# A change to a kernel

A Trainium2 kernel in raw Bass. Each change is traced through the code before it is run; then its result is given, and at the end why.

## The inputs

From the reference program:

~~~python
kernel_name = 'mk_seq_preln_d1_jaxref_r4_1eb070'
_drawn_inputs = setup_inputs
def setup_inputs(seed: int=0):
    np.random.seed(seed)
    _w = jnp.asarray
    def _L0_attn_setup():
        import jax, jax.numpy as jnp
        import numpy as np
        import math
        B, N, E, D = (4, 2048, 256, 64)
        key = jax.random.key(seed)
        kx, kq, kk, kv, ko = jax.random.split(key, 5)
        x = jax.random.normal(kx, (B, N, E), dtype=jnp.float32)
        wq = jnp.sign(jax.random.normal(kq, (D, E), dtype=jnp.float32)) / math.sqrt(E)
        wk = jnp.sign(jax.random.normal(kk, (D, E), dtype=jnp.float32)) / math.sqrt(E)
        wv = jnp.sign(jax.random.normal(kv, (D, E), dtype=jnp.float32)) / math.sqrt(E)
        wo = jnp.sign(jax.random.normal(ko, (E, D), dtype=jnp.float32)) / math.sqrt(D)
        return {'x': x, 'wq': wq, 'wk': wk, 'wv': wv, 'wo': wo}
    _L0_attn_in = _L0_attn_setup()
    def _L0_ffn_setup():
        import jax, jax.numpy as jnp
        import numpy as np
        from jax import lax
        H = 256
        E = 8
        E_MLP = E - 4
        TOP_K = 2
        I = 128
        KC = 4
        SHARED_SCALE = 1.0
        key = jax.random.key(seed)
        ks = jax.random.split(key, 8)
        B, S = (4, 1024)
        s_h = 1.0 / np.sqrt(H)
        s_i = 1.0 / np.sqrt(I)
        return {'hidden_states': jax.random.normal(ks[0], (B, S, H), dtype=jnp.float32), 'Wr': jax.random.normal(ks[1], (H, E), dtype=jnp.float32) * s_h, 'router_bias': jnp.zeros((E,), dtype=jnp.float32), 'Wg': jax.random.normal(ks[2], (E_MLP, H, I), dtype=jnp.float32) * s_h, 'Wu': jax.random.normal(ks[3], (E_MLP, H, I), dtype=jnp.float32) * s_h, 'Wd': jax.random.normal(ks[4], (E_MLP, I, H), dtype=jnp.float32) * s_i, 'conv_w': jax.random.normal(ks[5], (KC, 1, H), dtype=jnp.float32) * (1.0 / np.sqrt(KC)), 'conv_b': jnp.zeros((H,), dtype=jnp.float32)}
    _L0_ffn_in = _L0_ffn_setup()
    _d = {'L0_attn_x': _L0_attn_in['x'], 'L0_attn_wq': _L0_attn_in['wq'], 'L0_attn_wk': _L0_attn_in['wk'], 'L0_attn_wv': _L0_attn_in['wv'], 'L0_attn_wo': _L0_attn_in['wo'], 'L0_ffn_Wr': _L0_ffn_in['Wr'], 'L0_ffn_router_bias': _L0_ffn_in['router_bias'], 'L0_ffn_Wg': _L0_ffn_in['Wg'], 'L0_ffn_Wu': _L0_ffn_in['Wu'], 'L0_ffn_Wd': _L0_ffn_in['Wd'], 'L0_ffn_conv_w': _L0_ffn_in['conv_w'], 'L0_ffn_conv_b': _L0_ffn_in['conv_b']}
    _x0 = _d['L0_attn_x']
    _d['L0_attn_x'] = jax.random.normal(jax.random.fold_in(jax.random.key(seed), 1), (8, 2048, 256), dtype=_x0.dtype)
    del _x0
    return _d
def setup_inputs(seed=0):
    import zlib
    import numpy as np
    out = dict(_drawn_inputs(seed))
    spreads = {'L0_ffn_router_bias': (0.0, 0.8), 'L0_ffn_conv_b': (0.0, 0.8)}
    factors = {'L0_ffn_Wr': 8.0,
     'L0_ffn_Wg': 8.0,
     'L0_ffn_Wu': 8.0,
     'L0_ffn_Wd': 8.0,
     'L0_ffn_conv_w': 8.0}
    for name, (base, spread) in spreads.items():
        noise = np.random.default_rng([zlib.crc32(name.encode()), seed]).standard_normal(out[name].shape)
        drawn = base * np.exp(spread * noise) if base else spread * noise
        out[name] = jnp.asarray(drawn.astype(out[name].dtype))
    for name, factor in factors.items():
        out[name] = (out[name] * factor).astype(out[name].dtype)
    return out
~~~

## The kernel

This version passes the check below. Parts that the changes do not touch are left out, as marked.

~~~python
import math
from contextlib import ExitStack
import concourse.bass as bass
from concourse import mybir
F32 = mybir.dt.float32
F32R = mybir.dt.float32r
U32 = mybir.dt.uint32
ALU = mybir.AluOpType
ACT = mybir.ActivationFunctionType
AXX = mybir.AxisListType.X
P = 128
LAG = {"I": -1, "L": 0, "A": 1, "Q": 2, "X": 4, "B": 5, "R": 6, "C": 7, "Y": 8}
UNROLL = 4
HEAD = 7
EPS_LN = 1e-5
EPS_W = 1e-9
ABSENT = -3.0e38
TAKEN = -2.0e38
LEAST = 2.0 ** -100
class Step:
    def __init__(self, r, s, groups):
        self.r, self.s, self.groups = r, s, groups
    def on(self, stage):
        return 0 <= UNROLL * self.r + self.s - LAG[stage] < self.groups
    def was_on(self, stage):
        return 0 <= UNROLL * self.r + self.s - 1 - LAG[stage] < self.groups
    def later(self, stage, n):
        return UNROLL * self.r + self.s - LAG[stage] >= n
    def first(self, stage):
        return (self.s - LAG[stage]) % UNROLL == 0
    def last(self, stage):
        return (self.s - LAG[stage]) % UNROLL == UNROLL - 1
    def group(self, stage):
        return UNROLL * self.r + (self.s - LAG[stage])
    def slot(self, stage, n):
        return (self.s - LAG[stage]) % n
    def before(self, stage, per=1, extra=0):
        n = UNROLL * self.r + self.s - LAG[stage]
        return per * min(max(n, 0), self.groups) + extra
    def uses(self, stage, n, per=1, extra=0):
        k = (self.s - LAG[stage]) // n
        return self.r * (UNROLL // n * per) + (k * per + extra)
    def chains(self, per=1, extra=0):
        k = (self.s - LAG["B"] - 1) // UNROLL + 1
        return per * min(max(self.r + k, 0), self.groups // UNROLL) + extra
    def chain(self):
        return self.first("B") and self.on("B")
    def drain(self):
        return self.on("C") and not self.on("A") and not self.chain()
def at(stage, group, groups):
    return Step(0, group + LAG[stage], groups)
GU_BANK = [k % 3 for k in range(8)]
def program(nc, x, wq, wkT, wvT, woT, wr, rbias, wg, wu, wd, convwb, cw_rows, out):
    T, H = x.shape
    D = wq.shape[0]
    NE = wr.shape[1]
    EM, _, I = wg.shape
    KC = convwb.shape[1] - 1
    HC = H // P
    TG = 4
    GT = TG * P
    NG = T // GT
    SCALE = math.sqrt(3.0 / D)
    assert D == 64 and I == P and HC == 2 and NG % UNROLL == 0
    ROUNDS = (NG + max(LAG.values())) // UNROLL
# ... lines 66 to 68 left out
    with ctx:
        def sb(name, shape, dt=F32):
            return ctx.enter_context(nc.sbuf_tensor(name, shape, dt))
        def bank(name):
            return ctx.enter_context(nc.psum_tensor(name, [P, 512], F32))
        def sem(name):
            return ctx.enter_context(nc.semaphore(name))
# ... lines 76 to 81 left out
        SQ = 32
# ... lines 83 to 118 left out
        PAD = KC - 1
        x2T = sb("x2T", [P, 2, HC, PAD + GT])
        x2T_hi = sb("x2T_hi", [P, 2, HC, GT], F32R)
        x2T_lo = sb("x2T_lo", [P, 2, HC, GT], F32R)
        turned = sb("turned", [SQ, P // SQ, TG, SQ])
        summed = sb("summed", [SQ, P // SQ, TG, NE])
# ... lines 125 to 163 left out
        ps_sh = [bank(f"ps_sh{k}") for k in range(2)]
# ... lines 165 to 176 left out
        stat1 = sem("stat1")
# ... lines 178 to 198 left out
        stat2 = sem("stat2")
# ... lines 200 to 205 left out
        x2T_ready = sem("x2T_ready")
        x2Thi_ready = sem("x2Thi_ready")
        x2Tlo_ready = sem("x2Tlo_ready")
# ... lines 209 to 211 left out
        turn_ready, sum_ready = sem("turn_ready"), sem("sum_ready")
        logits_loaded = sem("logits_loaded")
# ... lines 214 to 237 left out
        CT = HC * PAD
        N_CONST = 8
        N_LOADS = 6 + 2 * EM + 1
        RT = 9 + 2 * TG
        NSPLIT = 3
        def halved(st, extra=0):
            return max(st.before("A") - (HEAD - LAG["A"]), 0) + extra
        def xnT_slot(st, stage):
            return st.slot(stage, 2) if not st.later(stage, HEAD - LAG["A"] - 1) else 0
# ... lines 247 to 296 left out
            def body(st):
                if st.on("I"):
                    load_x(st)
                if st.on("Y"):
                    k = st.slot("Y", 4)
                    for h in range(2):
                        sp.wait_ge(out_ready, st.before("Y", 2, h + 1))
                        sp.dma_start(out_rows[:, bass.ds(st.group("Y") * TG + 2 * h, 2), :],
                                     acc[:, k, 2 * h:2 * h + 2]).then_inc(out_stored[k], 16)
                if st.on("R"):
                    move_logits(st)
                    spread_weights(st)
                if st.on("X"):
                    load_acc(st)
# ... lines 311 to 324 left out
        def _(pe):
# ... lines 326 to 427 left out
            def router(st):
                if st.before("R") == 0:
                    pe.wait_ge(wrlo_out, 1)
                b, q = ps_sh[0][0:SQ, :], st.slot("R", 2)
                pe.wait_ge(x2Tlo_ready, st.before("R", HC, 1))
                pe.wait_ge(x2Thi_ready, st.before("R", HC, HC))
                for c in range(HC):
                    nc.tensor.matmul(b, wr2[:, c], x2T_hi[:, q, c], start=(c == 0), stop=False,
                                     skip_group_check=True)
                for c in range(HC):
                    if c == 1:
                        pe.wait_ge(x2Tlo_ready, st.before("R", HC, HC))
                    last = nc.tensor.matmul(b, wr2[:, c], x2T_lo[:, q, c], start=False, stop=(c == HC - 1),
                                            skip_group_check=True)
# ... lines 442 to 463 left out
            def attention(st, h):
                if h == 0 and st.chain():
                    pe.wait_ge(flo_out, st.chains(1, 1))
                if st.before("B") == 1:
                    pe.wait_ge((x2Tlo_ready, turn_ready)[h], (HC, 1)[h])
                elif st.before("B") > 1 and h == 0:
                    pe.wait_ge(x2Tlo_ready, st.before("R", HC, HC))
                elif st.before("B") > 1:
                    pe.wait_ge(turn_ready, st.before("R", 1, 1))
                if h == 0:
                    pe.wait_ge(qhi_ready, st.before("B", 2, 2))
# ... lines 475 to 515 left out
            def head():
                b, r = at("B", 0, NG), at("R", 0, NG)
                pe.wait_ge(ident_ready, 1)
                gram_matrix(at("A", 0, NG))
                wq_transpose()
                for n in range(1, 4):
                    gram_matrix(at("A", n, NG))
                head_transpose(0)
                pe.wait_ge(w_loaded, 16 * N_LOADS)
                chain_gramT(b)
                chain_p1(b)
                chain_et(b)
                q_project(at("Q", 0, NG))
                pe.wait_ge(et_out, b.chains(2, 2))
                chain_f(b)
                attention(b, 0)
                attention(b, 1)
                head_transpose(1)
                gram_matrix(at("A", 4, NG))
                head_transpose(2)
                q_project(at("Q", 1, NG))
                x2_transpose(r, 0)
                x2_transpose(r, 1)
                gram_matrix(at("A", 5, NG))
                router(r)
                attention(at("B", 1, NG), 0)
                attention(at("B", 1, NG), 1)
                head_transpose(3)
                q_project(at("Q", 2, NG))
                head_transpose(4)
                q_project(at("Q", 3, NG))
                pe.wait_ge(wlo_ready, NSPLIT)
                gate_up(at("C", 0, NG), 0)
                gate_up(at("C", 0, NG), 1)
                q_project(at("Q", 4, NG))
                xn_transpose(at("A", 5, NG), 0)
                xn_transpose(at("A", 5, NG), 1)
# ... lines 553 to 617 left out
        def _(act):
            def copy(dst, src, scale=1.0):
                return nc.scalar.activation(dst, src, ACT.Copy, scale=scale)
            def silu(st, e):
                act.wait_ge(gu_done, st.before("C", 2 * EM, 2 * e + 1))
                if st.later("C", 1) or e > 1:
                    act.wait_ge(hid_ready, st.before("C", EM, e - 1))
                nc.scalar.activation(gate[:, e % 2], ps_gu[GU_BANK[2 * e]][:, :], ACT.Silu)\
                    .then_inc(gate_ready, 1)
            def hid_high(st, e):
                act.wait_ge(hid_ready, st.before("C", EM, e + 1))
                if st.later("C", 1) or e > 1:
                    act.wait_ge(down_done, st.before("C", EM, e - 1))
                copy(hid_hi[:, e % 2], hid[:, e % 2]).then_inc(hidhi_ready, 1)
            def x2T_out(st, c):
                act.wait_ge(x2T_done, st.before("R", HC, c + 1))
                q = st.slot("R", 2)
                if c == 0:
                    if st.later("R", 1):
                        act.wait_ge(halo_ready, st.before("R"))
                    if st.later("R", 2):
                        act.wait_ge(conv_ready, st.before("R", CT, -CT))
                        act.wait_ge(gu_done, st.before("R", 2 * EM, -2 * EM))
                copy(x2T[:, q, c, PAD:PAD + GT], ps_sh[c][:, :]).then_inc(x2T_ready, 1)
                copy(x2T_hi[:, q, c], ps_sh[c][:, :]).then_inc(x2Thi_ready, 1)
            def chain_copy(st, done, count, pairs, out_sem, scale=1.0):
                act.wait_ge(done, count)
                for dst, src in pairs:
                    copy(dst, src, scale).then_inc(out_sem, 1)
            def split_weights():
                act.wait_ge(w_loaded, 16 * N_LOADS)
                act.wait_ge(wr_zeroed, 1)
                copy(wr2[:, :, 0:NE], wr_sb[:, :, :]).then_inc(wrhi_out, 1)
                copy(wgu_hi[:, 0].rearrange("p e c i -> p (e c i)"), wg_st.rearrange("p e c i -> p (e c i)"))\
                    .then_inc(whi_ready, 1)
                copy(wgu_hi[:, 1].rearrange("p e c i -> p (e c i)"), wu_st.rearrange("p e c i -> p (e c i)"))\
                    .then_inc(whi_ready, 1)
                copy(wd_hi[:, :, :], wd_st).then_inc(whi_ready, 1)
            def wq_high():
                act.wait_ge(wqT_done, 1)
                copy(wq2[:, :, 0:D], ps_gu[0][:, 0:HC * D].rearrange("p (c d) -> p c d", c=HC)).then_inc(wqhi_out, 1)
            def q_high(st):
                act.wait_ge(q_done, st.before("Q", 1, 1))
                k = st.slot("Q", 4)
                if st.later("Q", 4):
                    act.wait_ge(attn_done, st.before("Q", 2, -6))
                copy(q1[:, k], ps_gu[2][:, :]).then_inc(qhi_ready, 1)
                act.wait_ge(qhi_ready, st.before("Q", 2, 1))
                copy(q2[D:P, k], q1[0:D, k].bitcast(F32)).then_inc(qhi_ready, 1)
            def xnT_high(st, c):
                act.wait_ge(xnT_done, st.before("A", HC, c + 1))
                copy(xnT_hi[:, xnT_slot(st, "A"), c], ps_sh[c][:, :]).then_inc(xnThi_ready, 1)
            def norm1(st):
                q, f = st.slot("L", 4), st.slot("L", 2)
                act.wait_ge(shift1_ready, st.before("L", 1, 1))
                if st.later("L", 4):
                    act.wait_ge(gram_done, st.before("L", 1, -3))
                    act.wait_ge(xnT_done, st.before("L", HC, -3 * HC))
                for t in range(TG):
                    nc.scalar.activation(xn[:, q, t], xa[:, q, t], ACT.Identity, bias=shift1[:, f, t:t + 1],
                                         scale=rstd1[:, f, t:t + 1]).then_inc(xn_ready, 1)
# ... lines 679 to 695 left out
            def gramT_copy(st):
                n = 2 if st.later("B", 1) else 1
                chain_copy(st, gramT_done, st.chains(1, 1),
                           [(gram[:, 4:4 + n], ps_gram[:, 0:n * P].rearrange("p (b n) -> p b n", b=n))], gramT_out)
            def p1_copy(st):
                chain_copy(st, p1_done, st.chains(1, 1),
                           [(p1[:, :, :], ps_gram[:, 0:HC * D].rearrange("p (c d) -> p c d", c=HC))], p1_out)
# ... lines 703 to 708 left out
            def halo(st):
                q = st.slot("R", 2)
                if st.later("R", 1):
                    act.wait_ge(x2T_ready, st.before("R", HC))
                if st.later("R", 2):
                    act.wait_ge(conv_ready, st.before("R", CT, -CT))
                if st.first("R"):
                    copy(x2T[:, q, :, 0:PAD], ident[:, 0:HC * PAD].rearrange("p (c n) -> p c n", c=HC), 0.0)\
                        .then_inc(halo_ready, 1)
                else:
                    copy(x2T[:, q, :, 0:PAD], x2T[:, 1 - q, :, GT:GT + PAD]).then_inc(halo_ready, 1)
            def score_size(st):
                act.wait_ge(logits_loaded, st.before("R", 64, 64))
                if st.later("R", 1):
                    act.wait_ge(cw_ready, st.before("R"))
                nc.scalar.activation(size[:, :], logits[:, :], ACT.Abs).then_inc(size_ready, 1)
                act.wait_ge(size_ready, st.before("R", 1, 1))
                nc.scalar.activation(mag[:, :], size[:, :], ACT.Identity, bias=least[:, :]).then_inc(mag_ready, 1)
            def score_dip(st):
                act.wait_ge(mag_ready, st.before("R", 1, 1))
                nc.scalar.activation(dip[:, :], mag[:, :], ACT.Silu, scale=-1.0).then_inc(dip_ready, 1)
            def conv_begin(st):
                q = st.slot("R", 2)
                act.wait_ge(x2T_ready, st.before("R", HC, HC))
                if st.later("R", 1):
                    act.wait_ge(conv_moved, st.before("R"))
                for c in range(HC):
                    nc.scalar.activation(conv[:, c], x2T[:, q, c, PAD:PAD + GT], ACT.Identity,
                                         bias=conv_w[:, c, KC:KC + 1], scale=conv_w[:, c, PAD:PAD + 1])\
                        .then_inc(tap_ready, 1)
            def xnT_head(n, c):
                act.wait_ge(xnT_done, n * HC + c + 1)
                copy(xnT_hi[:, n % 2, c], (ps_y, ps_gu)[n % 2][c][:, :]).then_inc(xnThi_ready, 1)
            def head():
                b, r = at("B", 0, NG), at("R", 0, NG)
                act.wait_ge(ident_ready, 1)
                nc.scalar.activation(spark[:, :], ident[0:1, 0:1], ACT.Silu)
                norm1(at("L", 0, NG))
                norm1(at("L", 1, NG))
                wq_high()
                norm1(at("L", 2, NG))
                norm1(at("L", 3, NG))
                split_weights()
                gram_copy(b)
                gramT_copy(b)
                p1_copy(b)
                et_copy(b)
                q_high(at("Q", 0, NG))
                f_copy(b)
                norm1(at("L", 4, NG))
                xnT_head(1, 0)
                xnT_head(1, 1)
                norm1(at("L", 5, NG))
                norm2(b)
                halo(r)
                x2T_out(r, 0)
                x2T_out(r, 1)
                xnT_head(2, 0)
                xnT_head(2, 1)
                q_high(at("Q", 1, NG))
                xnT_head(3, 0)
                xnT_head(3, 1)
                q_high(at("Q", 2, NG))
                score_size(r)
                score_dip(r)
                norm1(at("L", 6, NG))
                xnT_head(4, 0)
                xnT_head(4, 1)
                q_high(at("Q", 3, NG))
                norm2(at("B", 1, NG))
                conv_begin(r)
                q_high(at("Q", 4, NG))
                xnT_high(at("A", 5, NG), 0)
                xnT_high(at("A", 5, NG), 1)
            def body(st):
# ... lines 784 to 788 left out
                if r_on:
                    halo(st)
                    x2T_out(st, 0)
                if m_on:
                    gramT_copy(st)
                if r_on:
                    x2T_out(st, 1)
                if m_on:
                    p1_copy(st)
                if c_on:
                    silu(st, 1)
# ... lines 800 to 807 left out
                if c_on:
                    silu(st, 2)
                    hid_high(st, 1)
                if r_on:
                    score_size(st)
                    score_dip(st)
                if c_on:
                    q = st.slot("C", 2)
                    act.wait_ge(skip_ready, st.before("C", 2, 2))
                    for t in range(TG):
                        a = acc[:, st.slot("C", 4), t]
                        nc.scalar.activation(a, a, ACT.Identity, bias=skip_bias[:, q, t:t + 1],
                                             scale=skip_scale[:, q, t:t + 1]).then_inc(ident_added, 1)
                    for t in range(TG):
                        nc.scalar.activation(x2[:, q, t], x2[:, q, t], ACT.Relu, scale=cw[:, q, EM + 3, t:t + 1])\
                            .then_inc(relu_ready, 1)
                if c_on and st.drain():
                    hid_high(st, 2)
                    silu(st, 3)
                if r_on:
                    conv_begin(st)
                if c_on and not st.drain():
                    silu(st, 3)
                    hid_high(st, 2)
                if st.on("L"):
                    norm1(st)
                if st.on("B") and st.drain():
# ... lines 835 to 848 left out
        def _(dve):
            v = nc.vector
            def turn(sem, count):
                dve.wait_ge(sem, count)
                v.tensor_copy(tick[:, :], ident[0:1, 0:1])
            def hidden(st, e):
                dve.wait_ge(gatew_ready, st.before("C", EM, e + 1))
                dve.wait_ge(gu_done, st.before("C", 2 * EM, 2 * e + 2))
                if st.later("C", 1) or e > 1:
                    dve.wait_ge(hidlo_ready[e % 2], st.before("C", EM // 2, e // 2))
                v.tensor_tensor(hid[:, e % 2], ps_gu[GU_BANK[2 * e + 1]][:, :], gate[:, e % 2], ALU.mult)\
                    .then_inc(hid_ready, 1)
            def hid_low(st, e):
                dve.wait_ge(hidhi_ready, st.before("C", EM, e + 1))
                k = e % 2
                v.tensor_tensor(hid_lo[:, k], hid[:, k], hid_hi[:, k].bitcast(F32), ALU.subtract)\
                    .then_inc(hidlo_ready[k], 1)
            def conv_tap(st, n, parts=range(HC)):
                q, k = st.slot("C", 2), PAD - 1 - n
                for c in parts:
                    if n == 0:
                        dve.wait_ge(tap_ready, st.before("C", HC, c + 1))
                    else:
                        dve.wait_ge(conv_ready, st.before("C", CT, HC * (n - 1) + c + 1))
                    v.scalar_tensor_tensor(conv[:, c], x2T[:, q, c, k:k + GT], conv_w[:, c, k:k + 1],
                                           conv[:, c], ALU.mult, ALU.add).then_inc(conv_ready, 1)
            def xn_low(st):
                dve.wait_ge(xnhi_ready, halved(st, 1))
                dve.wait_ge(gram_done, st.before("A"))
                v.tensor_tensor(xn_lo, xn[:, st.slot("A", 4)], xn_hi.bitcast(F32), ALU.subtract)\
                    .then_inc(xnlo_ready, 1)
            def norm1_stats(st):
                q, f = st.slot("L", 4), st.slot("L", 2)
                dve.wait_ge(xa_loaded[q], st.uses("L", 4, 16, 16))
                if st.later("L", 2):
                    dve.wait_ge(shift1_ready, st.before("L", 1, -1))
                for t in range(TG):
                    v.bn_stats(stats1[:, f, t], xa[:, q, t]).then_inc(stat1, 1)
                turn(stat1, st.before("L", TG, TG))
                for t in range(TG):
                    v.bn_aggr(mv1[:, f, t], stats1[:, f, t]).then_inc(aggr1, 1)
            def residual(st, h):
                q = st.slot("B", 4)
                dve.wait_ge(attn_done, st.before("B", 2, h + 1))
                if h == 0:
                    dve.wait_ge(acc_loaded[q], st.uses("B", 4, 16, 16))
                two = acc[:, q, 2 * h:2 * h + 2].rearrange("p t n -> p (t n)")
                v.tensor_tensor(two, ps_sh[1 - h][:, :], two, ALU.add).then_inc(x1_ready, 1)
            def norm2_stats(st):
                dve.wait_ge(x1_ready, st.before("B", 2, 2))
                if st.later("B", 1):
                    dve.wait_ge(shift2_ready, st.before("B"))
                for t in range(TG):
                    v.bn_stats(stats2[:, t], acc[:, st.slot("B", 4), t]).then_inc(stat2, 1)
                turn(stat2, st.before("B", TG, TG))
                for t in range(TG):
                    v.bn_aggr(mv2[:, t], stats2[:, t]).then_inc(aggr2, 1)
            def flat(t):
                return t.rearrange("p t e -> p (t e)")
            HALF = 6 + TG
            def counted(st, start):
                issued = [start]
                def after():
                    dve.wait_ge(rt, st.before("R", RT, issued[0]))
# ... lines 913 to 916 left out
            def route(st):
                route_scores(st)
                route_weights(st)
            def route_scores(st):
                issued, after, done = counted(st, 0)
                dve.wait_ge(mag_ready, st.before("R", 1, 1))
                done(v.reciprocal(rmag[:, :], mag[:, :]))
                dve.wait_ge(dip_ready, st.before("R", 1, 1))
                after()
                done(v.tensor_tensor(minor[:, :], dip[:, :], rmag[:, :], ALU.mult))
                after()
                done(v.scalar_tensor_tensor(signed[:, :], logits[:, :], 0.0, minor[:, :], ALU.is_gt, ALU.add))
                after()
                done(v.scalar_tensor_tensor(flat(score[:, :, :]), signed[:, :], -1.0, signed[:, :], ALU.mult, ALU.max))
                after()
                done(v.tensor_tensor(biased[:, :, 0:NE], score[:, :, :],
                                     bias8[:, :].unsqueeze(1).broadcast_to([P, TG, NE]), ALU.add))
                turn(rt, st.before("R", RT, issued[0]))
                for t in range(TG):
                    done(v.max(top8[:, t], biased[:, t, 0:NE]))
                after()
                done(v.tensor_copy(two8[:, :, 0:2], top8[:, :, 0:2]))
                assert issued[0] == HALF
            def route_weights(st):
                q = st.slot("R", 2)
                issued, after, done = counted(st, HALF)
                turn(rt, st.before("R", RT, issued[0]))
                for t in range(TG):
                    done(v.match_replace(marked[:, t], two8[:, t], biased[:, t], TAKEN))
                after()
                done(v.scalar_tensor_tensor(raw[:, :, 0:NE], marked[:, :, 0:NE], TAKEN, score[:, :, :],
                                            ALU.is_equal, ALU.mult))
                after()
                done(v.tensor_reduce(wsum[:, :], raw[:, :, :], AXX, ALU.add))
                after()
                done(v.reciprocal(winv[:, :], wsum[:, :]))
                after()
                if st.later("R", 2):
                    dve.wait_ge(relu_ready, st.before("R", TG, -TG))
                    dve.wait_ge(coef_ready, st.before("R", 1, -1))
                v.tensor_tensor(cw[:, q].rearrange("p e t -> p t e"), raw[:, :, 0:NE],
                                winv[:, :].unsqueeze(2).broadcast_to([P, TG, NE]), ALU.mult).then_inc(cw_ready, 1)
                assert issued[0] == RT
                dve.wait_ge(cw_ready, st.before("R", 1, 1))
                if st.later("R", 1):
                    dve.wait_ge(cw_stored, st.before("R", 64))
                v.transpose(cwT[:, :], cw[:, q].rearrange("p e t -> p (e t)")).then_inc(cwT_ready, 1)
            def logits_turn(st):
                dve.wait_ge(router_done, st.before("R", 1, 1))
                v.transpose(turned[:, :, :, :].rearrange("p j t n -> p t j n"),
                            ps_sh[0][0:SQ, :].rearrange("p (t j n) -> p t j n", t=TG, j=P // SQ))\
                    .then_inc(turn_ready, 1)
                dve.wait_ge(turn_ready, st.before("R", 1, 1))
                if st.later("R", 1):
                    dve.wait_ge(logits_loaded, st.before("R", 64))
                v.tensor_tensor(summed[:, :, :, :].rearrange("p j t e -> p (j t) e"),
                                turned[:, :, :, 0:NE].rearrange("p j t e -> p (j t) e"),
                                turned[:, :, :, NE:2 * NE].rearrange("p j t e -> p (j t) e"), ALU.add)\
                    .then_inc(sum_ready, 1)
            def x2T_low(st, c):
                q = st.slot("R", 2)
                dve.wait_ge(x2Thi_ready, st.before("R", HC, c + 1))
                v.tensor_tensor(x2T_lo[:, q, c], ps_sh[c][:, :], x2T_hi[:, q, c].bitcast(F32), ALU.subtract)\
                    .then_inc(x2Tlo_ready, 1)
            def wq_low():
                dve.wait_ge(wqhi_out, 1)
                v.tensor_tensor(wq2[:, :, D:2 * D], ps_gu[0][:, 0:HC * D].rearrange("p (c d) -> p c d", c=HC),
                                wq2[:, :, 0:D].bitcast(F32), ALU.subtract).then_inc(wqlo_out, 1)
            def q_low(st):
                k = st.slot("Q", 4)
                dve.wait_ge(qhi_ready, st.before("Q", 2, 1))
                if st.later("Q", 4):
                    dve.wait_ge(attn_done, st.before("Q", 2, -6))
                v.tensor_tensor(q2[0:D, k], ps_gu[2][0:D, :], q1[0:D, k].bitcast(F32), ALU.subtract)\
                    .then_inc(qlo_ready, 1)
            def split_weights():
                dve.wait_ge(w_loaded, 16 * N_LOADS)
                dve.wait_ge(wrhi_out, 1)
                v.tensor_tensor(wr2[:, :, NE:2 * NE], wr_sb[:, :, :], wr2[:, :, 0:NE].bitcast(F32), ALU.subtract)\
                    .then_inc(wrlo_out, 1)
                dve.wait_ge(whi_ready, NSPLIT)
                for hi, lo, full in ((wgu_hi[:, 0].rearrange("p e c i -> p (e c i)"),
                                      wgu_lo[:, 0].rearrange("p e c i -> p (e c i)"),
                                      wg_st.rearrange("p e c i -> p (e c i)")),
                                     (wgu_hi[:, 1].rearrange("p e c i -> p (e c i)"),
                                      wgu_lo[:, 1].rearrange("p e c i -> p (e c i)"),
                                      wu_st.rearrange("p e c i -> p (e c i)")),
                                     (wd_hi[:, :, :], wd_lo[:, :, :], wd_st)):
                    v.tensor_tensor(lo, full, hi.bitcast(F32), ALU.subtract).then_inc(wlo_ready, 1)
            def output(st, h):
                k = st.slot("Y", 4)
                if h == 0:
                    dve.wait_ge(y_done, st.before("Y", 1, 1))
                else:
                    dve.wait_ge(down_done, st.before("Y", EM, EM))
                dve.wait_ge(relu_added[st.slot("Y", 2)], st.uses("Y", 2, 16, 16))
                two = acc[:, k, 2 * h:2 * h + 2].rearrange("p t n -> p (t n)")
                v.tensor_tensor(two, ps_y[h][:, :], two, ALU.add).then_inc(out_ready, 1)
            def f_low(st):
                dve.wait_ge(fhi_out, st.chains(2, 2))
                v.tensor_tensor(f2[D:P, :], ps_gram[D:P, 0:H], f1[D:P, :].bitcast(F32), ALU.subtract)\
                    .then_inc(flo_out, 1)
# ... lines 1019 to 1023 left out
            def xnT_low_head(n, c):
                dve.wait_ge(xnThi_ready, n * HC + c + 1)
                v.tensor_tensor(xnT_lo[:, n % 2, c], (ps_y, ps_gu)[n % 2][c][:, :], xnT_hi[:, n % 2, c].bitcast(F32),
                                ALU.subtract).then_inc(xnTlo_ready, 1)
            def head():
                b, r = at("B", 0, NG), at("R", 0, NG)
                for n in range(4):
                    norm1_stats(at("L", n, NG))
                wq_low()
                norm1_stats(at("L", 4, NG))
                split_weights()
                for c in range(HC):
                    dve.wait_ge(xnT_done, c + 1)
                    v.tensor_copy(xnT_hi[:, 0, c], ps_y[c][:, :]).then_inc(xnThi_ready, 1)
                    xnT_low_head(0, c)
                norm1_stats(at("L", 5, NG))
                q_low(at("Q", 0, NG))
                f_low(b)
                residual(b, 0)
                residual(b, 1)
                norm2_stats(b)
                xnT_low_head(1, 0)
                xnT_low_head(1, 1)
                norm1_stats(at("L", 6, NG))
                x2T_low(r, 0)
                x2T_low(r, 1)
                xnT_low_head(2, 0)
                xnT_low_head(2, 1)
                q_low(at("Q", 1, NG))
                logits_turn(r)
                residual(at("B", 1, NG), 0)
                residual(at("B", 1, NG), 1)
                norm2_stats(at("B", 1, NG))
                xnT_low_head(3, 0)
                xnT_low_head(3, 1)
                q_low(at("Q", 2, NG))
                xnT_low_head(4, 0)
                xnT_low_head(4, 1)
                route(r)
                q_low(at("Q", 3, NG))
                q_low(at("Q", 4, NG))
                xnT_low(at("A", 5, NG), 0)
                xnT_low(at("A", 5, NG), 1)
            def body(st):
# ... lines 1068 to 1074 left out
                    conv_tap(st, 1)
                if r_on and st.later("C", 1):
                    x2T_low(st, 0)
                if c_on:
                    conv_tap(st, 2, (0,))
                if y_on:
                    output(st, 0)
                if r_on and st.later("C", 1):
                    x2T_low(st, 1)
                if y_on:
                    output(st, 1)
                if c_on:
                    conv_tap(st, 2, (1,))
                    hidden(st, 0)
                if r_on:
                    logits_turn(st)
                if c_on:
                    hid_low(st, 0)
                    hidden(st, 1)
                if st.on("L"):
                    norm1_stats(st)
                if m_on:
                    f_low(st)
                drain = st.drain()
                if b_on and drain:
                    residual(st, 0)
                    residual(st, 1)
                    norm2_stats(st)
                if c_on:
                    hid_low(st, 1)
                if st.on("A"):
                    xn_low(st)
                if c_on:
                    hidden(st, 2)
                if b_on and not drain:
                    residual(st, 0)
                    residual(st, 1)
                    norm2_stats(st)
                if r_on:
                    route_scores(st)
                if c_on and drain:
                    hid_low(st, 2)
                if r_on:
                    route_weights(st)
                if c_on and not drain:
                    hid_low(st, 2)
                if c_on:
                    hidden(st, 3)
                if st.on("Q"):
# ... lines 1124 to 1132 left out
        def _(pool):
            g = nc.gpsimd
            g.memset(ident[:, :], 0.0).then_inc(zeroed, 1)
            pool.wait_ge(zeroed, 1)
            g.affine_select(out=ident[:, :], in_=ident[:, :], compare_op=ALU.not_equal, fill=1.0, base=0,
                            pattern=[[-1, P]], channel_multiplier=1).then_inc(ident_ready, 1)
# ... lines 1139 to 1146 left out
            g.memset(ones4[:, :], 1.0).then_inc(const_ready, 1)
            pool.wait_ge(const_ready, N_CONST)
            def norm_factors(mv, negm, rstd, shift, aggr, aggr_n, veps, veps_n, rstd_ready, rstd_n, ready):
                pool.wait_ge(aggr, aggr_n)
                g.tensor_tensor(mv[:, :, 1], mv[:, :, 1], eps_ln[:, :], ALU.add).then_inc(veps, 1)
                g.tensor_tensor(negm, zero4[:, :], mv[:, :, 0], ALU.subtract).then_inc(veps, 1)
                pool.wait_ge(veps, veps_n)
                g.tensor_tensor(rstd, mv[:, :, 1], half_neg[:, :], ALU.pow).then_inc(rstd_ready, 1)
                pool.wait_ge(rstd_ready, rstd_n)
                g.tensor_tensor(shift, negm, rstd, ALU.mult).then_inc(ready, 1)
            def norm1_factors(st):
                if st.on("L"):
                    f = st.slot("L", 2)
                    if st.later("L", 2):
                        pool.wait_ge(xn_ready, st.before("L", TG, -TG))
                    norm_factors(mv1[:, f], negm1[:, f], rstd1[:, f], shift1[:, f], aggr1, st.before("L", TG, TG), veps1,
                                 st.before("L", 2, 2), rstd1_ready, st.before("L", 1, 1), shift1_ready)
            def gate_weight(st, e):
                q = st.slot("C", 2)
                pool.wait_ge(cwb_loaded[q][e], st.uses("C", 2, 16, 16))
                pool.wait_ge(gate_ready, st.before("C", EM, e + 1))
                g.tensor_tensor(gate[:, e % 2], gate[:, e % 2], cwb[:, q, e], ALU.mult).then_inc(gatew_ready, 1)
            def last_low(st):
                pool.wait_ge(hidhi_ready, st.before("C", EM, EM))
                g.tensor_tensor(hid_lo[:, 1], hid[:, 1], hid_hi[:, 1].bitcast(F32), ALU.subtract)\
                    .then_inc(hidlo_ready[1], 1)
            def relu_add(st):
                pool.wait_ge(ident_added, st.before("C", TG, TG))
                pool.wait_ge(relu_ready, st.before("C", TG, TG))
                k, q = st.slot("C", 4), st.slot("C", 2)
                g.dma_start(acc[:, k].rearrange("p t n -> p (t n)"), x2[:, q].rearrange("p t n -> p (t n)"),
                            accum_op=ALU.add).then_inc(relu_added[q], 16)
            def norm2_factors(st):
                if st.later("B", 2):
                    pool.wait_ge(x2_ready, st.before("B", TG, -TG))
                q = st.slot("B", 2)
                if st.later("B", 2):
                    pool.wait_ge(skip_ready, st.before("B", 2, -2))
                norm_factors(mv2[:, :, :], negm2[:, :], rstd2[:, q], shift2[:, q], aggr2, st.before("B", TG, TG), veps2,
                             st.before("B", 2, 2), rstd2_ready, st.before("B", 1, 1), shift2_ready)
            def skip_factors(st):
                q = st.slot("R", 2)
                pool.wait_ge(cw_ready, st.before("R", 1, 1))
                if st.later("R", 2):
                    pool.wait_ge(ident_added, st.before("R", TG, -TG))
                g.tensor_tensor(coef[:, :], cw[:, q, EM], cw[:, q, EM + 2], ALU.add).then_inc(coef_ready, 1)
                pool.wait_ge(coef_ready, st.before("R", 1, 1))
                g.tensor_tensor(coef_rstd[:, :], coef[:, :], rstd2[:, q], ALU.mult).then_inc(coefr_ready, 1)
                g.tensor_tensor(skip_bias[:, q], coef[:, :], shift2[:, q], ALU.mult).then_inc(skip_ready, 1)
                pool.wait_ge(coefr_ready, st.before("R", 1, 1))
                g.tensor_tensor(skip_scale[:, q], coef_rstd[:, :], ones4[:, :], ALU.add).then_inc(skip_ready, 1)
            def head():
                for n in range(6):
                    norm1_factors(at("L", n, NG))
                norm2_factors(at("B", 0, NG))
                norm1_factors(at("L", 6, NG))
                norm2_factors(at("B", 1, NG))
                skip_factors(at("R", 0, NG))
            def body(st):
                c_on, r_on = st.on("C"), st.on("R")
                if c_on:
                    gate_weight(st, 0)
                    gate_weight(st, 1)
                if c_on:
                    gate_weight(st, 2)
                    norm1_factors(st)
                    if st.drain():
                        relu_add(st)
                        if st.on("B"):
                            norm2_factors(st)
                    gate_weight(st, 3)
                if c_on and not st.drain():
                    relu_add(st)
                if st.on("B") and not st.drain():
                    norm2_factors(st)
                if c_on:
                    last_low(st)
                if r_on:
                    skip_factors(st)
            head()
            steps(body)
def kernel(**inputs):
# ... lines 1229 to 1233 left out
    B, N, H = a["attn_x"].shape
    KC = a["ffn_conv_w"].shape[0]
    EM = a["ffn_Wg"].shape[0]
# ... lines 1237 to 1250 left out
    for name, v in laid_out.items():
        v = np.ascontiguousarray(v)
        arrays[f"in_{name}"] = v
        args.append(nc.dram_tensor(f"in_{name}", v.shape, mybir.dt.from_np(v.dtype), kind="ExternalInput").ap())
    group = 4 * P
    args.append(nc.dram_tensor("cw_rows", (B * N // group, EM, group), F32, kind="Internal").ap())
    args.append(nc.dram_tensor("out_0", (B * N, H), F32, kind="ExternalOutput").ap())
# ... lines 1258 to 1261 left out
~~~

## The check

Each version is built for the chip and then run in the instruction-level simulator with its race detector on. The run must end, and the outputs must be finite and agree with the reference within bounds. A version can fail by a data race, a semaphore race, a deadlock, NaN or inf, wrong values, a read of memory that it has not written, or a refusal by the build. The simulator fills memory that was never written with NaN and refuses most reads of bytes that still belong to an earlier tile.

## Change 1, to the kernel above

~~~diff
--- before.py
+++ after.py
@@ -430,6 +430,7 @@
                     pe.wait_ge(wrlo_out, 1)
                 b, q = ps_sh[0][0:SQ, :], st.slot("R", 2)
                 pe.wait_ge(x2Tlo_ready, st.before("R", HC, 1))
+                pe.wait_ge(x2T_ready, st.before("R", HC, 1))
                 pe.wait_ge(x2Thi_ready, st.before("R", HC, HC))
                 for c in range(HC):
                     nc.tensor.matmul(b, wr2[:, c], x2T_hi[:, q, c], start=(c == 0), stop=False,
@@ -466,8 +467,10 @@
                     pe.wait_ge(flo_out, st.chains(1, 1))
                 if st.before("B") == 1:
                     pe.wait_ge((x2Tlo_ready, turn_ready)[h], (HC, 1)[h])
+                    pe.wait_ge(x2T_ready, HC)
                 elif st.before("B") > 1 and h == 0:
                     pe.wait_ge(x2Tlo_ready, st.before("R", HC, HC))
+                    pe.wait_ge(x2T_ready, st.before("R", HC, HC))
                 elif st.before("B") > 1:
                     pe.wait_ge(turn_ready, st.before("R", 1, 1))
                 if h == 0:
@@ -638,8 +641,10 @@
                     if st.later("R", 2):
                         act.wait_ge(conv_ready, st.before("R", CT, -CT))
                         act.wait_ge(gu_done, st.before("R", 2 * EM, -2 * EM))
-                copy(x2T[:, q, c, PAD:PAD + GT], ps_sh[c][:, :]).then_inc(x2T_ready, 1)
                 copy(x2T_hi[:, q, c], ps_sh[c][:, :]).then_inc(x2Thi_ready, 1)
+            def x2T_copy(st, c):
+                act.wait_ge(x2Tlo_ready, st.before("R", HC, c + 1))
+                copy(x2T[:, st.slot("R", 2), c, PAD:PAD + GT], ps_sh[c][:, :]).then_inc(x2T_ready, 1)
             def chain_copy(st, done, count, pairs, out_sem, scale=1.0):
                 act.wait_ge(done, count)
                 for dst, src in pairs:
@@ -763,6 +768,8 @@
                 halo(r)
                 x2T_out(r, 0)
                 x2T_out(r, 1)
+                x2T_copy(r, 0)
+                x2T_copy(r, 1)
                 xnT_head(2, 0)
                 xnT_head(2, 1)
                 q_high(at("Q", 1, NG))
@@ -789,10 +796,12 @@
                 if r_on:
                     halo(st)
                     x2T_out(st, 0)
+                    x2T_copy(st, 0)
                 if m_on:
                     gramT_copy(st)
                 if r_on:
                     x2T_out(st, 1)
+                    x2T_copy(st, 1)
                 if m_on:
                     p1_copy(st)
                 if c_on:
@@ -808,27 +817,23 @@
                 if c_on:
                     silu(st, 2)
                     hid_high(st, 1)
-                if r_on:
-                    score_size(st)
-                    score_dip(st)
-                if c_on:
                     q = st.slot("C", 2)
                     act.wait_ge(skip_ready, st.before("C", 2, 2))
                     for t in range(TG):
                         a = acc[:, st.slot("C", 4), t]
                         nc.scalar.activation(a, a, ACT.Identity, bias=skip_bias[:, q, t:t + 1],
                                              scale=skip_scale[:, q, t:t + 1]).then_inc(ident_added, 1)
+                if r_on:
+                    score_size(st)
+                    score_dip(st)
+                if c_on:
                     for t in range(TG):
                         nc.scalar.activation(x2[:, q, t], x2[:, q, t], ACT.Relu, scale=cw[:, q, EM + 3, t:t + 1])\
                             .then_inc(relu_ready, 1)
-                if c_on and st.drain():
                     hid_high(st, 2)
                     silu(st, 3)
                 if r_on:
                     conv_begin(st)
-                if c_on and not st.drain():
-                    silu(st, 3)
-                    hid_high(st, 2)
                 if st.on("L"):
                     norm1(st)
                 if st.on("B") and st.drain():
@@ -860,6 +865,10 @@
                     .then_inc(hid_ready, 1)
             def hid_low(st, e):
                 dve.wait_ge(hidhi_ready, st.before("C", EM, e + 1))
+                if e == 1 and st.on("L"):
+                    dve.wait_ge(stat1, st.before("L", TG, TG))
+                if e == 2 - st.drain() and st.on("B"):
+                    dve.wait_ge(stat2, st.before("B", TG, TG))
                 k = e % 2
                 v.tensor_tensor(hid_lo[:, k], hid[:, k], hid_hi[:, k].bitcast(F32), ALU.subtract)\
                     .then_inc(hidlo_ready[k], 1)
@@ -884,9 +893,14 @@
                     dve.wait_ge(shift1_ready, st.before("L", 1, -1))
                 for t in range(TG):
                     v.bn_stats(stats1[:, f, t], xa[:, q, t]).then_inc(stat1, 1)
-                turn(stat1, st.before("L", TG, TG))
+            def norm1_aggr(st):
+                f = st.slot("L", 2)
                 for t in range(TG):
                     v.bn_aggr(mv1[:, f, t], stats1[:, f, t]).then_inc(aggr1, 1)
+            def norm1_both(st):
+                norm1_stats(st)
+                turn(stat1, st.before("L", TG, TG))
+                norm1_aggr(st)
             def residual(st, h):
                 q = st.slot("B", 4)
                 dve.wait_ge(attn_done, st.before("B", 2, h + 1))
@@ -900,9 +914,13 @@
                     dve.wait_ge(shift2_ready, st.before("B"))
                 for t in range(TG):
                     v.bn_stats(stats2[:, t], acc[:, st.slot("B", 4), t]).then_inc(stat2, 1)
-                turn(stat2, st.before("B", TG, TG))
+            def norm2_aggr(st):
                 for t in range(TG):
                     v.bn_aggr(mv2[:, t], stats2[:, t]).then_inc(aggr2, 1)
+            def norm2_both(st):
+                norm2_stats(st)
+                turn(stat2, st.before("B", TG, TG))
+                norm2_aggr(st)
             def flat(t):
                 return t.rearrange("p t e -> p (t e)")
             HALF = 6 + TG
@@ -963,16 +981,11 @@
                 v.transpose(cwT[:, :], cw[:, q].rearrange("p e t -> p (e t)")).then_inc(cwT_ready, 1)
             def logits_turn(st):
                 dve.wait_ge(router_done, st.before("R", 1, 1))
+                if st.later("R", 1):
+                    dve.wait_ge(sum_ready, st.before("R"))
                 v.transpose(turned[:, :, :, :].rearrange("p j t n -> p t j n"),
                             ps_sh[0][0:SQ, :].rearrange("p (t j n) -> p t j n", t=TG, j=P // SQ))\
                     .then_inc(turn_ready, 1)
-                dve.wait_ge(turn_ready, st.before("R", 1, 1))
-                if st.later("R", 1):
-                    dve.wait_ge(logits_loaded, st.before("R", 64))
-                v.tensor_tensor(summed[:, :, :, :].rearrange("p j t e -> p (j t) e"),
-                                turned[:, :, :, 0:NE].rearrange("p j t e -> p (j t) e"),
-                                turned[:, :, :, NE:2 * NE].rearrange("p j t e -> p (j t) e"), ALU.add)\
-                    .then_inc(sum_ready, 1)
             def x2T_low(st, c):
                 q = st.slot("R", 2)
                 dve.wait_ge(x2Thi_ready, st.before("R", HC, c + 1))
@@ -1028,23 +1041,23 @@
             def head():
                 b, r = at("B", 0, NG), at("R", 0, NG)
                 for n in range(4):
-                    norm1_stats(at("L", n, NG))
+                    norm1_both(at("L", n, NG))
                 wq_low()
-                norm1_stats(at("L", 4, NG))
+                norm1_both(at("L", 4, NG))
                 split_weights()
                 for c in range(HC):
                     dve.wait_ge(xnT_done, c + 1)
                     v.tensor_copy(xnT_hi[:, 0, c], ps_y[c][:, :]).then_inc(xnThi_ready, 1)
                     xnT_low_head(0, c)
-                norm1_stats(at("L", 5, NG))
+                norm1_both(at("L", 5, NG))
                 q_low(at("Q", 0, NG))
                 f_low(b)
                 residual(b, 0)
                 residual(b, 1)
-                norm2_stats(b)
+                norm2_both(b)
                 xnT_low_head(1, 0)
                 xnT_low_head(1, 1)
-                norm1_stats(at("L", 6, NG))
+                norm1_both(at("L", 6, NG))
                 x2T_low(r, 0)
                 x2T_low(r, 1)
                 xnT_low_head(2, 0)
@@ -1053,7 +1066,7 @@
                 logits_turn(r)
                 residual(at("B", 1, NG), 0)
                 residual(at("B", 1, NG), 1)
-                norm2_stats(at("B", 1, NG))
+                norm2_both(at("B", 1, NG))
                 xnT_low_head(3, 0)
                 xnT_low_head(3, 1)
                 q_low(at("Q", 2, NG))
@@ -1075,33 +1088,37 @@
                     conv_tap(st, 1)
                 if r_on and st.later("C", 1):
                     x2T_low(st, 0)
-                if c_on:
-                    conv_tap(st, 2, (0,))
                 if y_on:
                     output(st, 0)
+                if c_on:
+                    hidden(st, 0)
                 if r_on and st.later("C", 1):
                     x2T_low(st, 1)
                 if y_on:
                     output(st, 1)
                 if c_on:
-                    conv_tap(st, 2, (1,))
-                    hidden(st, 0)
+                    conv_tap(st, 2, (0,))
                 if r_on:
                     logits_turn(st)
                 if c_on:
+                    conv_tap(st, 2, (1,))
                     hid_low(st, 0)
                     hidden(st, 1)
-                if st.on("L"):
-                    norm1_stats(st)
-                if m_on:
-                    f_low(st)
                 drain = st.drain()
                 if b_on and drain:
                     residual(st, 0)
                     residual(st, 1)
                     norm2_stats(st)
+                if m_on:
+                    f_low(st)
+                if st.on("L"):
+                    norm1_stats(st)
                 if c_on:
                     hid_low(st, 1)
+                if st.on("L"):
+                    norm1_aggr(st)
+                if b_on and drain:
+                    norm2_aggr(st)
                 if st.on("A"):
                     xn_low(st)
                 if c_on:
@@ -1110,14 +1127,13 @@
                     residual(st, 0)
                     residual(st, 1)
                     norm2_stats(st)
+                if c_on:
+                    hid_low(st, 2)
+                if b_on and not drain:
+                    norm2_aggr(st)
                 if r_on:
                     route_scores(st)
-                if c_on and drain:
-                    hid_low(st, 2)
-                if r_on:
                     route_weights(st)
-                if c_on and not drain:
-                    hid_low(st, 2)
                 if c_on:
                     hidden(st, 3)
                 if st.on("Q"):
@@ -1184,6 +1200,14 @@
                     pool.wait_ge(skip_ready, st.before("B", 2, -2))
                 norm_factors(mv2[:, :, :], negm2[:, :], rstd2[:, q], shift2[:, q], aggr2, st.before("B", TG, TG), veps2,
                              st.before("B", 2, 2), rstd2_ready, st.before("B", 1, 1), shift2_ready)
+            def logits_sum(st):
+                pool.wait_ge(turn_ready, st.before("R", 1, 1))
+                if st.later("R", 1):
+                    pool.wait_ge(logits_loaded, st.before("R", 64))
+                g.tensor_tensor(summed[:, :, :, :].rearrange("p j t e -> p (j t) e"),
+                                turned[:, :, :, 0:NE].rearrange("p j t e -> p (j t) e"),
+                                turned[:, :, :, NE:2 * NE].rearrange("p j t e -> p (j t) e"), ALU.add)\
+                    .then_inc(sum_ready, 1)
             def skip_factors(st):
                 q = st.slot("R", 2)
                 pool.wait_ge(cw_ready, st.before("R", 1, 1))
@@ -1201,22 +1225,22 @@
                 norm2_factors(at("B", 0, NG))
                 norm1_factors(at("L", 6, NG))
                 norm2_factors(at("B", 1, NG))
+                logits_sum(at("R", 0, NG))
                 skip_factors(at("R", 0, NG))
             def body(st):
                 c_on, r_on = st.on("C"), st.on("R")
                 if c_on:
                     gate_weight(st, 0)
                     gate_weight(st, 1)
+                if r_on:
+                    logits_sum(st)
                 if c_on:
                     gate_weight(st, 2)
                     norm1_factors(st)
-                    if st.drain():
-                        relu_add(st)
-                        if st.on("B"):
-                            norm2_factors(st)
+                    relu_add(st)
+                    if st.drain() and st.on("B"):
+                        norm2_factors(st)
                     gate_weight(st, 3)
-                if c_on and not st.drain():
-                    relu_add(st)
                 if st.on("B") and not st.drain():
                     norm2_factors(st)
                 if c_on:
~~~

### Trace

1. The diff in order.
   - PE `router`: adds a wait on `x2T_ready` before writing bank `ps_sh[0]`.
   - PE `attention`: two added waits on `x2T_ready`.
   - ACT `x2T_out`: loses the `x2T` copy; new `x2T_copy` reads `ps_sh[c]`, waits on `x2Tlo_ready`, increments `x2T_ready`.
   - ACT head and body: `x2T_copy` calls placed after each `x2T_out` (head: after both).
   - ACT body: `acc` affine goes ahead of `score_size`; `hid_high(2)`, `silu(3)` always in that order, before `conv_begin`.
   - DVE `hid_low`: waits on `stat1`, `stat2`.
   - DVE `norm1_stats`, `norm2_stats`: split into stats, aggr and `*_both`.
   - DVE `logits_turn`: loses the sum; gains a wait on `sum_ready`.
   - DVE head and body: new names; `hidden(0)`, `conv_tap(2)`, residual, `f_low`, `hid_low(2)` moved.
   - Pool: new `logits_sum` over `turned`/`summed`; `relu_add` moved ahead of `gate_weight(3)`.

2. PSUM readers of `ps_sh[c]`. For R group n, ACT copies to `x2T_hi` (`x2Thi_ready` 2n+c+1). DVE `x2T_low` waits for that and raises `x2Tlo_ready`. ACT `x2T_copy` waits `st.before("R", HC, c + 1)` = 2n+c+1. The Trainium skill's PSUM page says two engines in one bank and quadrant collide even when both only read; here the three reads are strictly serial.

3. Does a PE write catch the late read? `router` writes `ps_sh[0]`, and now waits `x2T_ready` ≥ 2n+1, which is `x2T_copy(0)`. `attention` h=0 writes `ps_sh[1]` (`residual` reads `ps_sh[1 - h]`) and waits 2n+2. With h=1 it targets `ps_sh[0]`, behind `turn_ready` ≥ n+1, which follows `router_done`. At B group 1 both halves wait `HC` = 2. In the last R step (group NG-1 = 31) B is off, and only `router` is printed as following. Transpose writers come after these; their own waits are left out.

4. Does the `x2T` buffer keep its guards? The waits on `halo_ready`, `conv_ready` and `gu_done` stay in `x2T_out` c=0, earlier in the same ACT queue. For n=2, `conv_ready` ≥ CT·2-CT = 6 means group 0's taps have ended before slot 0 is overwritten. `conv_begin` and the next `halo` wait on `x2T_ready`, which still counts exactly these copies. No stale read follows.

5. Does `x2T_copy` deadlock the head? ACT stops at `x2T_copy(r, 0)` until DVE `x2T_low(r, 0)`. DVE before it needs `xnT_head(1,*)`, already issued by ACT, and `norm1_both` of group 6: `shift1_ready` ≥ 5, from Pool's group 4. That needs `aggr1` from DVE earlier and `xn_ready` ≥ 12, ACT's norm1 of groups 0 to 2. All lie behind the stop, so it opens.

6. Body, first trip: step 7 has C0, R1, B2, A6, L7. ACT `x2T_copy(st, 1)` needs DVE `x2T_low(st, 1)`, and from the next step on (C≥1) printed `hidden(st, 0)` sits in front of it. That needs `gatew_ready` from Pool, fed by `silu(st, 0)`. Its call is in left-out lines, but `gate_ready` counting in order and the printed `silu(st, 1)` after `p1_copy` put it ahead. `gu_done` 2 is met in step 7 since the PE head ran `gate_up(at("C", 0, NG), 0)` and `gate_up(at("C", 0, NG), 1)`. `output(st, 0)` also precedes; the old router already waited for an `x2T_low(1)` behind that same `y_done`. The position of `chain_et` relative to the preceding `down` is left out.

7. `conv_tap(st, 2, (1,))` now follows `logits_turn`, which waits `router_done`. Could PE need `conv_ready` before `router`? The printed head runs `router` without any conv step, and the body order of `conv_transpose` is left out, so nothing printed makes a cycle. The tap's own count, CT·n+2+2 for c=1, is raised by the earlier tap of the same chunk; the c=0 then c=1 order is kept.

8. ACT reorder. The `acc` affine needs `skip_ready` 2n+2 for the C group, produced by Pool in the previous step for the same group as R. `rstd2` in that chain follows the `bn_stats` reads of `acc`, so the early affine meets no live reader there. `q` is assigned in the first `if c_on:` and reused for the relus. `hid_high(2)` needs `hidden(2)`, which needs `gate_weight(2)` and not `silu(3)`. `silu(3)` waits `hid_ready` ≥ 4n+2, freeing `gate[1]`. DVE `hid_low(2)`, now before routing, needs only `hid_high(2)`, and that no longer lies behind `conv_begin`.

9. Are statistics complete when `bn_aggr` reads them? The vector page of the Trainium skill warns that the pipeline drain does not make a same-engine read-after-write safe, so the wait matters. Normal step: `norm1_stats`, then `hid_low(1)` with `stat1` ≥ 4n+4, then `norm1_aggr`. `norm2_stats`, then `hid_low(2)` with `stat2`, then `norm2_aggr`. In drain `2 - st.drain()` is 1, matching `norm2_aggr` after `hid_low(1)`. L or B on implies C on in the body, since C0 is at step 7 and C ends latest, so no aggr lacks its wait. The head uses `*_both` with `turn`.

10. Overwrites of statistics: group n waits `shift1_ready` ≥ n-1, so the same slot's Pool readers have finished before new stats and, later, new `mv1`. `mv2` is single: `shift2_ready` ≥ n covers it. `norm_factors` still waits `aggr1`/`aggr2` full counts.

11. `logits_sum` on Pool. Operands are fp32 in SBUF at partition 0, 32 partitions, same views as before, no PSUM. `turned` is written by DVE and awaited by `turn_ready` ≥ n+1; each Pool core stays in its own partitions. The next transpose waits `sum_ready` ≥ n, so `turned` is not overwritten early. `summed` waits `logits_loaded` ≥ 64n, all four DMAs of the preceding group. No DMA of group n can have raised it if `move_logits` waits on `sum_ready`; that line is left out.

12. Pool queue cycles. Head: `logits_sum` follows `norm2_factors` of B1, which needs `residual` of B1; PE `attention` there needs `q_high(1)` and `turn_ready` 1, both before ACT's `score_size`. No cycle. Body: `gate_weight(1)` needs `silu(1)`, `logits_sum` needs `logits_turn`, `gate_weight(2)` needs `silu(2)`; `norm1_factors` needs `norm1_aggr` after `hid_high(1)`. `relu_add` needs relus after `score_size`, which needs only `logits_sum`. `gate_weight(3)` then needs `silu(3)`, independent of `relu_add`. In drain `norm2_factors` needs `norm2_aggr`, behind `hid_low(1)` only.

13. `f_low` now precedes `norm1_stats`; it waits `fhi_out`, whose visible chain asks nothing of those statistics. Drain excludes `chain()`, so drain residuals do not pass a chain's `f_low`.

14. Weighing: no fault is found. The riskiest access is the late ACT read of `ps_sh[c]`, closed by `pe.wait_ge(x2T_ready, st.before("R", HC, 1))` and its `HC` counterpart in `attention`. What remains is a possible cycle through left-out PE order (`conv_transpose`, `chain_et`). The forecast is that it passes.

Verdict before the run: it passes the check (chance of passing: 80 in 100).

### Result

The version passed the check.

## Why change 1 passed

A near version failed with a data race:

~~~text
PsumBankConflict: PSUM bank conflict (core 0): DVE READ(ps_sh0) and the earlier Activation READ(ps_sh0) both use PSUM bank 6, partitions 0-31, and nothing orders them: the earlier instruction is Activation instruction #48 and engine DVE is only synchronized with Activation instructions through #47.
Prior Instruction I-7036 : ACT Activation out=[dt.float32@x2T_set+3:[[2060, 128], [1, 512]]] in=[dt.float32@ps_sh0_set:[[512, 128], [1, 512]], 0, 1, 0] func=ActivationFunctionType.Copy  update:S[x2T_ready]++1
[cut]
~~~

From that version to this one:

~~~diff
--- before.py
+++ after.py
@@ -643,5 +643,7 @@
                         act.wait_ge(gu_done, st.before("R", 2 * EM, -2 * EM))
                 copy(x2T_hi[:, q, c], ps_sh[c][:, :]).then_inc(x2Thi_ready, 1)
-                copy(x2T[:, q, c, PAD:PAD + GT], ps_sh[c][:, :]).then_inc(x2T_ready, 1)
+            def x2T_copy(st, c):
+                act.wait_ge(x2Tlo_ready, st.before("R", HC, c + 1))
+                copy(x2T[:, st.slot("R", 2), c, PAD:PAD + GT], ps_sh[c][:, :]).then_inc(x2T_ready, 1)
             def chain_copy(st, done, count, pairs, out_sem, scale=1.0):
                 act.wait_ge(done, count)
@@ -767,4 +769,6 @@
                 x2T_out(r, 0)
                 x2T_out(r, 1)
+                x2T_copy(r, 0)
+                x2T_copy(r, 1)
                 xnT_head(2, 0)
                 xnT_head(2, 1)
@@ -793,8 +797,10 @@
                     halo(st)
                     x2T_out(st, 0)
+                    x2T_copy(st, 0)
                 if m_on:
                     gramT_copy(st)
                 if r_on:
                     x2T_out(st, 1)
+                    x2T_copy(st, 1)
                 if m_on:
                     p1_copy(st)
~~~

The change splits ACT's two reads of `ps_sh[c]` and issues the `x2T` read after the `x2T_hi` read. DVE's `x2T_low` reads the same bank and waits only for `x2Thi_ready`, which no longer covers the later ACT read. `act.wait_ge(x2Tlo_ready, st.before("R", HC, c + 1))` in `x2T_copy` closes this: the late read starts only after `x2T_low` of that c has finished.

The near version lacks that wait and issues the `x2T` copy directly after the `x2T_hi` copy. Its message names ACT instruction #48, the copy into `x2T_set+3` (PAD = 3: slot 0, c = 0), with DVE synchronized only through #47, likely the `x2T_hi` copy. The DVE instruction is not printed. It is likely `x2T_low`, because `logits_turn` follows `router`, which waits `x2T_ready` ≥ 2n+1.

The original kernel was safe because the `x2T` copy came first on ACT's in-order queue, so `x2Thi_ready` covered both reads.

The rule comes from the message and the Trainium skill's PSUM page, which agree: two engines' reads of one bank and quadrant also conflict. PE's next writers wait on `x2T_ready` in `router` and `attention`.

On a chip. No chip run of this version is shown, and a pass in the simulator leaves that open.

The trace in hindsight. The forecast was right. Step 2 decided it, by ordering the three reads through `x2Thi_ready` and `x2Tlo_ready`; step 3 closed the PE overwrite by `router` and `attention`.

Step 12 is false in two places. "which needs only `logits_sum`": `score_size` waits on `logits_loaded` ≥ 64n+64 and, from group 1, on `cw_ready` ≥ n. "behind `hid_low(1)` only": in drain `norm2_aggr` also stands behind `residual`'s `attn_done` and `acc_loaded` waits and `norm2_stats`'s `shift2_ready` wait. Neither adds a cycle in the printed lines. Step 8 is false where it says `hid_low(2)` "needs only `hid_high(2)`": outside drain, with B on, it also waits on `stat2`, as step 9 says. The `norm2_stats` earlier on the same DVE queue raises that count, so no cycle follows.

Steps 3, 6, 7, 11 and 13 leaned on unprinted lines: the waits of the transposes that write `ps_sh`, the call of `silu(st, 0)`, `chain_et`, `conv_transpose`, `move_logits` and the meaning of `m_on`. The pass settles for the simulator that no cycle or race arises there.

To carry over. When a PSUM read is moved behind the instruction whose semaphore another engine waits on, check that the moved read is itself ordered against that engine's read of the same bank, and that the bank's next writer waits for the moved read.
